# A change to a kernel

A Trainium2 kernel in Tile. Each change is traced through the code before it is run; then its result is given, and at the end why.

## The inputs

From the reference program:

~~~python
kernel_name = 'mk_decoder_preln_d2_seqx_r4_3b2358'
~~~

The reference program's inputs, by name, type and shape:

~~~text
x: float32 [16, 112, 512]
ctx_2048: float32 [16, 375, 512]
mask_BxSx4224_bf0: bool [16, 112, 1056]
L0_attn_weight_qkv: float32 [768, 512]
L0_attn_weight_proj: float32 [512, 512]
L0_xattn_ln_w: float32 [512]
L0_xattn_ln_b: float32 [512]
L0_xattn_wq: float32 [2048, 512]
L0_xattn_wq_scale: float32 []
L0_xattn_q_in_scale: float32 [512]
L0_xattn_wqx: float32 [2048, 512]
L0_xattn_wqx_scale: float32 []
L0_xattn_qx_in_scale: float32 [512]
L0_xattn_wk: float32 [1024, 512]
L0_xattn_wk_scale: float32 []
L0_xattn_k_in_scale: float32 [512]
L0_xattn_wv: float32 [1024, 512]
L0_xattn_wv_scale: float32 []
L0_xattn_v_in_scale: float32 [512]
L0_xattn_w_kv_x: float32 [2048, 512]
L0_xattn_qln_w: float32 [128]
L0_xattn_qln_b: float32 [128]
L0_xattn_kln_w: float32 [128]
L0_xattn_kln_b: float32 [128]
L0_xattn_qxln_w: float32 [128]
L0_xattn_qxln_b: float32 [128]
L0_xattn_kxln_w: float32 [128]
L0_xattn_kxln_b: float32 [128]
L0_xattn_wproj: float32 [512, 4096]
L0_xattn_proj_w_scale: float32 []
L0_xattn_proj_in_scale: float32 []
L0_xattn_proj_smooth: float32 [4096]
L0_ffn_gate_w: float32 [512, 8]
L0_ffn_w1: float32 [8, 512, 448]
L0_ffn_w2: float32 [8, 448, 512]
L0_ffn_w3: float32 [8, 512, 448]
L0_ffn_sw1: float32 [512, 448]
L0_ffn_sw2: float32 [448, 512]
L0_ffn_sw3: float32 [512, 448]
L0_ffn_expert_bias: float32 [8]
L1_attn_Wq: float32 [512, 512]
L1_attn_bq: float32 [512]
L1_attn_Wk: float32 [512, 512]
L1_attn_bk: float32 [512]
L1_attn_Wv: float32 [512, 512]
L1_attn_bv: float32 [512]
L1_attn_Wo: float32 [512, 512]
L1_attn_bo: float32 [512]
L1_xattn_wq: float32 [512, 512]
L1_xattn_wk: float32 [512, 512]
L1_xattn_wv: float32 [512, 512]
L1_xattn_wo: float32 [512, 512]
L1_ffn_W_up: float32 [2048, 512]
L1_ffn_W_gate: float32 [2048, 512]
L1_ffn_W_down: float32 [512, 2048]
~~~

## The kernel

This version passes the check below. Parts that the changes do not touch are left out, as marked.

~~~python
import math
from contextlib import ExitStack
import concourse.bass as bass
import concourse.tile as tile
from concourse import mybir
from concourse._compat import with_exitstack
from concourse.masks import make_identity
F32 = mybir.dt.float32
BF16 = mybir.dt.bfloat16
U16 = mybir.dt.uint16
AF = mybir.ActivationFunctionType
ALU = mybir.AluOpType
AX = mybir.AxisListType
PSUM = bass.MemoryType.PSUM
DRAM = bass.MemoryType.DRAM
P = 128
B, S, D = 16, 112, 512
SC = 375
CC = 125
NCH = 3
KC = D // P
GB = 4
NB = B // GB
NT = GB * S
E, HID = 8, 448
HC = 112
FQ = 4
SLOTS, SLOT = 4, 6144
NEG = -1.0e30
EPS = 1e-5
ROUND = 1.5 * 2.0**23
FP8_MAX = 448.0
V_LNW, V_LNB, V_INS, V_QLN, V_KLN, V_QXLN, V_KXLN, V_SMOOTH, V_BQ, V_BK, V_END = (
    0, 4, 8, 24, 26, 28, 30, 32, 64, 68, 72,
)
S_WQ, S_WK, S_WV, S_WQX, S_PIN, S_PW, S_END = 0, 1, 2, 3, 4, 5, 6
def bc(ap, shape):
    return ap.to_broadcast(shape)
class Ctx:
    pass
def chunks(slot, at, c, n, rows=P):
    return slot[:rows, at : at + c * n].rearrange("p (c n) -> p c n", c=c)
def row_stats(k, rows, t):
    nc, n = k.nc, len(rows)
    st = k.small.tile([t, n, 6], F32, tag="bn_st", name="bn_st")
    mv = k.small.tile([t, n, 2], F32, tag="bn_mv", name="bn_mv")
    rs = k.small.tile([t, n], F32, tag="bn_rs", name="bn_rs")
    for i, r in enumerate(rows):
        nc.vector.bn_stats(st[:, i, :], r)
        nc.vector.bn_aggr(mv[:, i, :], st[:, i, :])
    nc.scalar.activation(rs, mv[:, :, 1], AF.Sqrt, bias=k.eps[:t])
    nc.vector.reciprocal(rs, rs)
    return mv, rs
def normalize(k, dst, src, mv, rs, i):
    k.nc.vector.tensor_scalar(
        dst, src, mv[:, i, 0:1], rs[:, i : i + 1], ALU.subtract, ALU.mult
    )
def transposed(k, src, t):
    ps = k.psum.tile([P, KC, t], F32, tag="tr", name="ps_xt", bufs=2)
    for c in range(KC):
        k.nc.tensor.transpose(ps[:, c, :], src[:, c * P : (c + 1) * P], k.ident[:t, :t])
    return ps
def block_xt(k, wk, rows, t):
    nc = k.nc
    xt = wk.tile([P, KC, len(rows) * t], F32, tag="xt", name="xt", bufs=2)
    mv, rs = row_stats(k, rows, t)
    for i, r in enumerate(rows):
        xn = wk.tile([t, D], F32, tag="xn", name="xn", bufs=2)
        normalize(k, xn, r, mv, rs, i)
        nc.scalar.copy(xt[:, :, i * t : (i + 1) * t], transposed(k, xn, t))
    return xt
def softmax_rows(k, wk, ps, t, n, kk, scale, mask):
    nc = k.nc
    sc = wk.tile([t, n, kk], F32, tag="sm_s", name="sm_s", bufs=3)
    mx = k.small.tile([t, n], F32, tag="sm_m", name="sm_m")
    sm = k.small.tile([t, n], F32, tag="sm_d", name="sm_d")
# ... lines 77 to 80 left out
        src, scale = sc, 1.0
    else:
        src = ps
    nc.vector.tensor_reduce(mx, src, AX.X, ALU.max)
    nc.vector.tensor_tensor(sc, src, bc(mx.unsqueeze(2), [t, n, kk]), ALU.subtract)
    nc.scalar.activation(sc, sc, AF.Exp, scale=scale)
# ... lines 87 to 90 left out
def narrow_heads(k, wk, xt, t, ng, qw, q_evac, kw, k_evac, v_of, scale, mask):
    nc, n = k.nc, ng * t
    at = wk.tile([P, KC, GB * t], F32, tag="at", name="at", bufs=2)
    for g in range(KC):
        qp = k.psum.tile([P, 512], F32, tag="mm", name="ps_q", bufs=3)
# ... lines 96 to 99 left out
        qt = wk.tile([P, GB * t], F32, tag="qt", name="qt", bufs=2)
        q_evac(qt[:, :n], qp[:, :n], g)
        kp = k.psum.tile([P, 512], F32, tag="mm", name="ps_k", bufs=3)
# ... lines 103 to 113 left out
        for i in range(ng):
            tok = slice(i * t, (i + 1) * t)
            ps = k.psum.tile([t, 4, t], F32, tag="sc", name="ps_s", bufs=2)
            nc.tensor.matmul(ps, qt[:, tok], kd[:, :, tok], start=True, stop=True)
            pr = softmax_rows(k, wk, ps, t, 4, t, scale, mask)
            pt = k.psum.tile([t, 4, t], F32, tag="tr", name="ps_pt", bufs=2)
            for j in range(4):
                nc.tensor.transpose(pt[:, j, :], pr[:, j, :], k.ident[:t, :t])
            ptt = wk.tile([t, 4, t], F32, tag="ptt", name="ptt", bufs=2)
            nc.scalar.copy(ptt, pt)
            av = k.psum.tile([P, t], F32, tag="acc", name="ps_av", bufs=1)
# ... lines 125 to 131 left out
def out_rows(k, at, w, i, t, nk=KC):
    po = k.psum.tile([t, D], F32, tag="mm", name="ps_o", bufs=3)
    for c in range(nk):
        k.nc.tensor.matmul(
            po, at[:, c, i * t : (i + 1) * t], w[:, c, :], start=c == 0, stop=c == nk - 1
        )
    return po
def diagonals(k, pool, n):
    k.diag, k.n_diag = [], 0
    for i in range(2):
        kd = pool.tile([P, 4, n], F32, tag=f"kd{i}", name=f"kd{i}")
        k.nc.gpsimd.memset(kd, 0.0)
        k.diag.append(kd)
def stage_attn0(k):
    nc, slot = k.nc, k.slots["attn0", 0]
# ... lines 147 to 150 left out
    with k.tc.tile_pool(name="s1", bufs=1) as wk:
        mask = wk.tile([P, P], F32, tag="mask", name="mask")
# ... lines 153 to 162 left out
        diagonals(k, wk, GB * P)
        def keep(dst, src, *_):
            nc.scalar.copy(dst, src)
        def keep_k(dst, src, g, j):
            (nc.vector.tensor_copy if j % 2 else nc.scalar.copy)(dst, src)
        total = B * S // P
        rows = [k.x_rows[:, i, :] for i in range(total)]
        for i, row in enumerate(rows):
            nc.scalar.dma_start(out=row, in_=k.a["x_sb"][i * P : (i + 1) * P, :])
        for t0 in range(0, total, GB):
            ng = min(GB, total - t0)
            xt = block_xt(k, wk, rows[t0 : t0 + ng], P)
            vn = wk.tile([P, GB, P], F32, tag="vn", name="vn", bufs=2)
            for i in range(ng):
                pv = k.psum.tile([P, P], F32, tag="mm", name="ps_v", bufs=3)
# ... lines 178 to 198 left out
def load_residual(k):
    rows = k.x_dram.rearrange("(s b) d -> b s d", b=B)
    for b in range(B):
        k.nc.sync.dma_start(out=k.x[:, b, :], in_=rows[b])
def to_fp8(k, y, m, t):
    nc = k.nc
    nc.vector.tensor_scalar(y, y, FP8_MAX, -FP8_MAX, ALU.min, ALU.max)
    nc.vector.tensor_scalar(m.bitcast(U16), y.bitcast(U16), 0x7F80, None, ALU.bitwise_and)
    nc.vector.tensor_scalar(m, m, 2.0**-6, 1.5 * 2.0**20, ALU.max, ALU.mult)
    nc.vector.tensor_tensor(t, y, m, ALU.add)
    nc.vector.tensor_tensor(t, t, m, ALU.subtract)
def head_norm(k, wk, x, t, n):
    nc = k.nc
    mean = k.small.tile([t, n], F32, tag=f"hn_m{n}", name="hn_m")
    var = k.small.tile([t, n], F32, tag=f"hn_v{n}", name="hn_v")
    sq = wk.tile([t, n, P], F32, tag="sq", name="sq", bufs=1)
# ... lines 215 to 221 left out
    nc.gpsimd.tensor_tensor(x, x, bc(var.unsqueeze(2), [t, n, P]), ALU.mult)
def scaled_shift(k, dst, src, at):
    k.nc.scalar.activation(
        dst, src, AF.Identity, bias=k.vec[:, at + 1 : at + 2], scale=k.vec[:, at : at + 1]
    )
def project_heads(k, wk, av, acc, wp, h0, first, last):
    nc = k.nc
    y = wk.tile([P, 4, S], BF16, tag="cat_y", name="cat_y", bufs=2)
    m = wk.tile([P, 4, S], BF16, tag="cat_m", name="cat_m", bufs=2)
    t = wk.tile([P, 4, S], F32, tag="cat_t", name="cat_t", bufs=2)
    nc.vector.tensor_tensor(
        y, av, bc(k.r_smooth[:, h0 : h0 + 4].unsqueeze(2), [P, 4, S]), ALU.mult
    )
    to_fp8(k, y, m, t)
    for h in range(4):
        nc.tensor.matmul(
            acc, t[:, h, :], wp[:, h, :], start=first and h == 0, stop=last and h == 3
        )
def add_scaled(k, b, acc):
    k.nc.vector.scalar_tensor_tensor(
        k.x[:, b, :], acc, k.c_proj[:S], k.x[:, b, :], ALU.mult, ALU.add
    )
def stage_fp8_self(k):
    nc = k.nc
    slots = [k.slots["self", q] for q in range(4)]
    with k.tc.tile_pool(name="s2a", bufs=1) as wk:
        for b in range(B):
            z = k.x[:, b, :]
            for i in range(2):
                mv, rs = row_stats(k, [z], S)
                xn = wk.tile([S, D], F32, tag=f"xn{i}", name=f"xn{i}", bufs=2)
# ... lines 253 to 255 left out
            ln = wk.tile([P, KC, S], F32, tag="ln", name="ln", bufs=2)
# ... lines 257 to 260 left out
            y = wk.tile(sh, BF16, tag="xq_y", name="xq_y")
            m = wk.tile(sh, BF16, tag="xq_m", name="xq_m")
            xq = wk.tile(sh, F32, tag="xq", name="xq", bufs=2)
# ... lines 264 to 268 left out
            acc = k.psum.tile([S, D], F32, tag="acc", name="ps_acc", bufs=1)
            for q in range(4):
# ... lines 271 to 274 left out
                qk = wk.tile([S, 6, P], F32, tag="qk", name="qk", bufs=2)
                v = wk.tile([S, 2, P], F32, tag="v", name="v", bufs=2)
                pq = k.psum.tile([S, 512], F32, tag="mm", name="ps_q", bufs=3)
# ... lines 278 to 283 left out
                pkv = k.psum.tile([S, 4, P], F32, tag="mm", name="ps_kv", bufs=3)
# ... lines 285 to 297 left out
                qt = wk.tile([P, 4, S], F32, tag="qt", name="qt", bufs=2)
                kt = wk.tile([P, 2, S], F32, tag="kt", name="kt", bufs=2)
                for dst, h0, n, at in ((qt, 0, 4, V_QLN), (kt, 4, 2, V_KLN)):
                    ps = k.psum.tile([P, n, S], F32, tag="tr", name="ps_t", bufs=2)
# ... lines 302 to 304 left out
                ps = k.psum.tile([S, 4, S], F32, tag="sc", name="ps_s", bufs=2)
# ... lines 306 to 310 left out
                pt = k.psum.tile([S, 4, S], F32, tag="tr", name="ps_pt", bufs=2)
                for h in range(4):
                    nc.tensor.transpose(pt[:, h, :], pr[:, h, :], k.ident[:S, :S])
                ptt = wk.tile([S, 4, S], F32, tag="ptt", name="ptt", bufs=2)
                nc.scalar.copy(ptt, pt)
                av = k.psum.tile([P, 4, S], F32, tag="mm", name="ps_av", bufs=3)
# ... lines 317 to 325 left out
def exp_rows(k, dst, src, scale, sums):
    nc, t = k.nc, dst.shape[0]
    mx = k.small.tile([t, 1], F32, tag="ex_m", name="ex_m", bufs=4)
    nc.vector.tensor_reduce(mx, src, AX.X, ALU.max)
    nc.vector.tensor_scalar(mx, mx, -scale, None, ALU.mult)
    nc.scalar.activation(dst, src, AF.Exp, bias=mx, scale=scale, accum_out=sums)
def stage_fp8_cross(k):
    nc = k.nc
    slots = [k.slots["cross", q] for q in range(4)]
    scale = 1.0 / math.sqrt(P)
    with k.tc.tile_pool(name="s2b", bufs=1) as wk:
        for b in range(B):
            xq = wk.tile([P, KC, S], F32, tag="xq", name="xq", bufs=2)
            nc.sync.dma_start(out=xq, in_=k.xqx_dram[b])
            ct = wk.tile([P, KC, SC], F32, tag="ct", name="ct", bufs=2)
            nc.sync.dma_start(out=ct, in_=k.a["ctx_t"][b])
            acc = k.psum.tile([S, D], F32, tag="acc", name="ps_acc", bufs=1)
            for q in range(4):
# ... lines 344 to 346 left out
                qn = wk.tile([S, 4, P], F32, tag="qn", name="qn", bufs=2)
                kn = wk.tile([CC, 2 * NCH, P], F32, tag="kn", name="kn", bufs=2)
                vn = wk.tile([CC, NCH, 2, P], F32, tag="vn", name="vn", bufs=2)
                pq = k.psum.tile([S, 512], F32, tag="mm", name="ps_q", bufs=3)
# ... lines 351 to 356 left out
                for ch in range(NCH):
                    pkv = k.psum.tile([CC, 4, P], F32, tag="mm", name="ps_kv", bufs=3)
# ... lines 359 to 367 left out
                qt = wk.tile([P, 4, S], F32, tag="qt", name="qt", bufs=2)
                ps = k.psum.tile([P, 4, S], F32, tag="tr", name="ps_t", bufs=2)
# ... lines 370 to 372 left out
                kt = wk.tile([P, 2, SC], F32, tag="kt", name="kt", bufs=2)
                for g in range(2):
                    ps = k.psum.tile([P, NCH, CC], F32, tag="tr", name="ps_t", bufs=2)
# ... lines 376 to 380 left out
                sums = k.small.tile([S, 4], F32, tag="cx_s", name="cx_s")
                heads = []
                for h in range(4):
                    ps = k.psum.tile([S, SC], F32, tag="sc", name="ps_s", bufs=2)
                    nc.tensor.matmul(ps, qt[:, h, :], kt[:, h // 2, :], start=True, stop=True)
                    pr = wk.tile([S, SC], F32, tag="pr", name="pr", bufs=6)
                    exp_rows(k, pr, ps, scale, sums[:, h : h + 1])
                    heads.append(pr)
                nc.vector.reciprocal(sums, sums)
                for h in range(4):
                    nc.vector.tensor_scalar(
                        heads[h], heads[h], sums[:, h : h + 1], None, ALU.mult
                    )
                ptt = wk.tile([CC, NCH, 4, S], F32, tag="ptt", name="ptt", bufs=1)
                for ch in range(NCH):
                    pt = k.psum.tile([CC, 4, S], F32, tag="tr", name="ps_pt", bufs=2)
                    for h in range(4):
                        nc.tensor.transpose(
                            pt[:, h, :], heads[h][:, ch * CC : (ch + 1) * CC], k.ident[:S, :S]
                        )
                    nc.scalar.copy(ptt[:, ch], pt)
                av = k.psum.tile([P, 4, S], F32, tag="mm", name="ps_av", bufs=3)
                for g in range(2):
                    for ch in range(NCH):
# ... lines 405 to 408 left out
                        )
                project_heads(k, wk, av, acc, wp, 16 + 4 * q, q == 0, q == 3)
                if b == B - 1:
                    load_next(k)
            add_scaled(k, b, acc)
def gates(k, wk, xts, gt):
    nc = k.nc
    gw = wk.tile([P, KC, E], F32, tag="gw", name="gw")
    nc.sync.dma_start(out=gw, in_=k.a["L0_ffn_gate_w"].rearrange("(c p) e -> p c e", p=P))
    bias = wk.tile([S, E], F32, tag="gbias", name="gbias")
    nc.sync.dma_start(out=bias, in_=k.a["gate_bias"].partition_broadcast(S))
    sh = [S, B, E]
    new = lambda n: wk.tile(sh, F32, tag=n, name=n)
    one = lambda n: wk.tile([S, B], F32, tag=n, name=n)
    io, s, bs, eq, c, sel = (new(f"g_{n}") for n in ("io", "s", "bs", "eq", "c", "sel"))
    m, d = one("g_m"), one("g_d")
    nc.gpsimd.iota(
        io, pattern=[[0, B], [1, E]], base=0, channel_multiplier=0,
        allow_small_or_imprecise_dtypes=True,
    )
    ps = k.psum.tile(sh, F32, tag="acc", name="ps_g", bufs=1)
    for b in range(B):
        for c4 in range(KC):
            nc.tensor.matmul(
                ps[:, b, :], xts[:, c4, b * S : (b + 1) * S], gw[:, c4, :],
                start=c4 == 0, stop=c4 == KC - 1,
            )
    wide = lambda v: bc(v.unsqueeze(2), sh)
    nc.vector.tensor_reduce(m, ps, AX.X, ALU.max)
    nc.vector.tensor_tensor(s, ps, wide(m), ALU.subtract)
    nc.scalar.activation(s, s, AF.Exp)
    nc.vector.tensor_reduce(d, s, AX.X, ALU.add)
    nc.vector.reciprocal(d, d)
    nc.vector.tensor_tensor(s, s, wide(d), ALU.mult)
    nc.vector.tensor_tensor(bs, s, bc(bias.unsqueeze(1), sh), ALU.add)
    for i in range(2):
        nc.vector.tensor_reduce(m, bs, AX.X, ALU.max)
        nc.vector.tensor_tensor(eq, bs, wide(m), ALU.is_equal)
        nc.vector.scalar_tensor_tensor(c, eq, -64.0, io, ALU.mult, ALU.add)
        nc.vector.tensor_reduce(d, c, AX.X, ALU.min)
        nc.vector.tensor_tensor(eq, c, wide(d), ALU.is_equal)
        if i == 0:
            nc.vector.tensor_copy(sel, eq)
            nc.vector.scalar_tensor_tensor(bs, eq, NEG, bs, ALU.mult, ALU.add)
        else:
            nc.vector.tensor_tensor(sel, sel, eq, ALU.add)
    nc.vector.tensor_tensor(s, s, sel, ALU.mult)
    for g in range(NB):
        pt = k.psum.tile([E, NT], F32, tag="tr", name="ps_gt", bufs=2)
        for i in range(GB):
            nc.tensor.transpose(
                pt[:, i * S : (i + 1) * S], s[:, g * GB + i, :], k.ident[:S, :S]
            )
        nc.vector.tensor_copy(gt[:, g * NT : (g + 1) * NT], pt)
def stage_moe(k):
    nc = k.nc
    with k.tc.tile_pool(name="s3", bufs=1) as wk:
        xt = wk.tile([P, KC, B * S], F32, tag="xts", name="xts")
        for g in range(NB):
            rows = [k.x[:, g * GB + i, :] for i in range(GB)]
            mv, rs = row_stats(k, rows, S)
            for i in range(GB):
                b = g * GB + i
                xn = wk.tile([S, D], F32, tag="xn", name="xn", bufs=2)
                normalize(k, xn, rows[i], mv, rs, i)
                nc.scalar.copy(xt[:, :, b * S : (b + 1) * S], transposed(k, xn, S))
        pick = wk.tile([E, E, P], F32, tag="pick", name="pick")
        nc.gpsimd.memset(pick, 1.0)
        nc.gpsimd.affine_select(
            out=pick, in_=pick, pattern=[[-1, E], [0, P]], compare_op=ALU.is_equal, fill=0.0,
            base=0, channel_multiplier=1,
        )
        gt = wk.tile([E, B * S], F32, tag="gt", name="gt")
        for e in range(-1, E):
            slot = k.slots["expert", e]
            if e == 0:
                gates(k, wk, xt, gt)
            w1 = chunks(slot, 0, KC, HID)
            w3 = chunks(slot, KC * HID, KC, HID)
            w2 = chunks(slot, 2 * KC * HID, 4, D, HC)
            for g in range(NB):
                tok = slice(g * NT, (g + 1) * NT)
                xs = xt[:, :, tok]
                if e >= 0:
                    pg = k.psum.tile([P, NT], F32, tag="acc", name="ps_pg", bufs=1)
                    nc.tensor.matmul(pg, pick[:, e, :], gt[:, tok], start=True, stop=True)
                    xs = wk.tile([P, KC, NT], F32, tag="xs", name="xs", bufs=2)
                    nc.vector.tensor_tensor(
                        xs, xt[:, :, tok], bc(pg.unsqueeze(1), [P, KC, NT]), ALU.mult
                    )
                h = wk.tile([HC, 4, NT], F32, tag="h", name="h", bufs=2)
                for f in range(4):
                    cols = slice(f * HC, (f + 1) * HC)
                    p1 = k.psum.tile([HC, NT], F32, tag="sc", name="ps_1", bufs=2)
                    p3 = k.psum.tile([HC, NT], F32, tag="tr", name="ps_3", bufs=2)
                    for pp, w in ((p1, w1), (p3, w3)):
                        for c in range(KC):
                            nc.tensor.matmul(
                                pp, w[:, c, cols], xs[:, c, :], start=c == 0, stop=c == 3
                            )
                    sl = wk.tile([HC, NT], F32, tag="xn", name="sl", bufs=2)
                    nc.scalar.activation(sl, p1, AF.Silu)
                    nc.vector.tensor_tensor(h[:, f, :], sl, p3, ALU.mult)
                for i in range(GB):
                    b = g * GB + i
                    po = out_rows(k, h, w2, i, S, 4)
                    nc.vector.tensor_tensor(k.x[:, b, :], k.x[:, b, :], po, ALU.add)
            load_next(k)
def stage_attn1(k):
    nc = k.nc
    wq, wkk = (chunks(k.slots["attn1", 0], 2048 * i, KC, D) for i in range(2))
    wv, wo = (chunks(k.slots["attn1", 1], 2048 * i, KC, D) for i in range(2))
    root = 1.0 / math.sqrt(math.sqrt(32.0))
    with k.tc.tile_pool(name="s4", bufs=1) as wk:
        mask = wk.tile([S, S], F32, tag="mask", name="mask")
        nc.gpsimd.memset(mask, 0.0)
        nc.gpsimd.affine_select(
            out=mask, in_=mask, pattern=[[-1, S]], compare_op=ALU.is_ge, fill=NEG,
            base=0, channel_multiplier=1,
        )
        rows = wk.tile([S, 2, D], F32, tag="rows", name="rows")
        nc.sync.dma_start(out=rows, in_=k.a["attn1_rows"].partition_broadcast(S))
        diagonals(k, wk, NT)
        def q_evac(dst, src, g):
            nc.vector.tensor_scalar(
                dst, src, k.vec[:, V_BQ + g : V_BQ + g + 1], root, ALU.add, ALU.mult
            )
        def k_evac(dst, src, g, j):
            bias = k.vec[32 * j : 32 * j + 32, V_BK + g : V_BK + g + 1]
            nc.vector.tensor_scalar(dst, src, bias, root, ALU.add, ALU.mult)
        for g in range(NB):
            xt = block_xt(k, wk, [k.x[:, g * GB + i, :] for i in range(GB)], S)
            vn = wk.tile([S, GB, D], F32, tag="vn", name="vn")
            for i in range(GB):
                pv = out_rows(k, xt, wv, i, S)
                nc.vector.tensor_tensor(vn[:, i, :], pv, rows[:, 0, :], ALU.add)
            at = narrow_heads(
                k, wk, xt, S, GB,
                lambda c, h: wq[:, c, h * P : (h + 1) * P], q_evac,
                lambda c, h: wkk[:, c, h * P : (h + 1) * P], k_evac,
                lambda i, h, j: vn[:, i, h * P + 32 * j : h * P + 32 * j + 32],
                1.0, mask,
            )
            for i in range(GB):
                b = g * GB + i
                po = out_rows(k, at, wo, i, S)
                ob = wk.tile([S, D], F32, tag="ob", name="ob", bufs=2)
                nc.vector.tensor_tensor(ob, po, rows[:, 1, :], ALU.add)
                nc.gpsimd.tensor_tensor(k.x[:, b, :], k.x[:, b, :], ob, ALU.add)
    load_next(k)
    load_next(k)
def stage_cross1(k):
# ... lines 561 to 563 left out
    scale = 1.0 / math.sqrt(D)
    with k.tc.tile_pool(name="s5", bufs=1) as wk:
        for g in range(NB):
            xt = block_xt(k, wk, [k.x[:, g * GB + i, :] for i in range(GB)], S)
            qt = wk.tile([P, KC, NT], F32, tag="qt", name="qt")
            kt = wk.tile([P, KC, NT], F32, tag="kt", name="kt")
            for n, (dst, w) in enumerate(((qt, wq), (kt, wkk))):
                for f in range(KC):
                    pp = k.psum.tile([P, NT], F32, tag="mm", name="ps_p", bufs=3)
# ... lines 573 to 580 left out
            for i in range(GB):
                b = g * GB + i
                tok = slice(i * S, (i + 1) * S)
                ct = wk.tile([P, KC, SC], F32, tag="ct", name="ct", bufs=2)
                nc.sync.dma_start(out=ct, in_=k.a["ctx_t"][b])
                cn = wk.tile([CC, NCH, D], F32, tag="cn", name="cn", bufs=2)
# ... lines 587 to 589 left out
                vn = wk.tile([S, D], F32, tag="vn", name="vn", bufs=2)
                nc.scalar.copy(vn, out_rows(k, xt, wv, i, S))
                ps = k.psum.tile([S, SC + S], F32, tag="sc", name="ps_s", bufs=2)
# ... lines 593 to 600 left out
                pr = wk.tile([S, SC + S], F32, tag="pr", name="pr", bufs=2)
                sums = k.small.tile([S, 1], F32, tag="c1_s", name="c1_s")
# ... lines 603 to 605 left out
                pt = k.psum.tile([CC, 4, S], F32, tag="tr", name="ps_pt", bufs=2)
# ... lines 607 to 611 left out
                ptt = wk.tile([CC, 4, S], F32, tag="ptt", name="ptt", bufs=2)
                nc.scalar.copy(ptt[:, :NCH, :], pt[:, :NCH, :])
                nc.vector.tensor_copy(ptt[:S, NCH, :], pt[:S, NCH, :])
                av = k.psum.tile([P, KC, S], F32, tag="acc", name="ps_av", bufs=1)
# ... lines 616 to 624 left out
                at = wk.tile([P, KC, S], F32, tag="at", name="at", bufs=2)
# ... lines 626 to 629 left out
def stage_ffn(k):
    nc = k.nc
    slots = [k.slots["ffn", q] for q in range(FQ)]
    with k.tc.tile_pool(name="s6", bufs=1) as wk:
        sums = wk.tile([P, 3, FQ], F32, tag="sums", name="sums")
# ... lines 635 to 639 left out
        tot = wk.tile([P, 3], F32, tag="tot", name="tot")
        nc.vector.tensor_reduce(tot, sums, AX.X, ALU.add)
        ones = wk.tile([P, P], F32, tag="ones", name="ones")
        nc.gpsimd.memset(ones, 1.0)
        pt = k.psum.tile([P, 3], F32, tag="acc", name="ps_tot", bufs=1)
        nc.tensor.matmul(pt, ones, tot, start=True, stop=True)
        sc = wk.tile([P, 3], F32, tag="scale", name="scale")
        rc = wk.tile([P, 3], F32, tag="rscale", name="rscale")
        nc.vector.tensor_scalar(sc, pt, 1.0 / (4 * D * D), 1e-8, ALU.mult, ALU.add)
        nc.vector.reciprocal(rc, sc)
        def ternary(q, m):
            w = slots[q][:, 2048 * m : 2048 * (m + 1)]
            t = wk.tile([P, 2048], F32, tag="tern", name="tern", bufs=2)
            nc.vector.tensor_scalar(t, w, rc[:, m : m + 1], ROUND, ALU.mult, ALU.add)
            nc.vector.tensor_scalar(t, t, ROUND, 1.0, ALU.subtract, ALU.min)
            nc.vector.tensor_scalar(t, t, -1.0, sc[:, m : m + 1], ALU.max, ALU.mult)
            nc.gpsimd.tensor_tensor(t, t, w, ALU.subtract)
            nc.gpsimd.tensor_tensor(w, w, t, ALU.add)
        for g in range(NB):
            xt = block_xt(k, wk, [k.x[:, g * GB + i, :] for i in range(GB)], S)
            hs = []
            for q in range(FQ):
# ... lines 662 to 666 left out
                h = wk.tile([P, 4, NT], F32, tag="h", name="h", bufs=5)
                for f in range(4):
                    cols = slice(f * P, (f + 1) * P)
                    pu = k.psum.tile([P, NT], F32, tag="sc", name="ps_u", bufs=2)
                    pg = k.psum.tile([P, NT], F32, tag="tr", name="ps_g", bufs=2)
                    for pp, w in ((pu, wu), (pg, wg)):
                        for c in range(KC):
                            nc.tensor.matmul(
                                pp, w[:, c, cols], xt[:, c, :], start=c == 0, stop=c == 3
                            )
                    sl = wk.tile([P, NT], F32, tag="sl", name="sl", bufs=2)
                    nc.scalar.activation(sl, pu, AF.Silu)
                    nc.vector.tensor_tensor(h[:, f, :], sl, pg, ALU.mult)
                hs.append(h)
            if g == 0:
                for q in range(FQ):
                    ternary(q, 2)
            for i in range(GB):
                b = g * GB + i
                po = k.psum.tile([S, D], F32, tag="mm", name="ps_o", bufs=3)
                for q in range(FQ):
                    wd = chunks(slots[q], 4096, 4, D)
                    for f in range(4):
                        nc.tensor.matmul(
                            po, hs[q][:, f, i * S : (i + 1) * S], wd[:, f, :],
                            start=q == 0 and f == 0, stop=q == FQ - 1 and f == 3,
                        )
                xo = wk.tile([S, D], F32, tag="xo", name="xo", bufs=2)
                nc.vector.tensor_tensor(xo, po, k.x[:, b, :], ALU.add)
                nc.sync.dma_start(out=k.out[b], in_=xo)
def load_next(k):
    if not k.loads:
        return
    what, i = k.loads.pop(0)
    if what == "expert":
        pre, at = ("L0_ffn_w", i) if i >= 0 else ("L0_ffn_sw", slice(None))
        w1, w2, w3 = (k.a[f"{pre}{n}"][at] for n in (1, 2, 3))
        parts = [
            w1.rearrange("(c p) n -> p c n", p=P),
            w3.rearrange("(c p) n -> p c n", p=P),
            w2.rearrange("(c p) n -> p c n", p=HC),
        ]
    else:
        w = k.a[f"{what}_w"][i]
        n = w.shape[-1]
        parts = [w[:, at : min(at + 2048, n)] for at in range(0, n, 2048)]
    slot = k.wpool.tile([P, SLOT], F32, tag="slot", name=f"w_{what}", bufs=SLOTS)
    at = 0
    for src in parts:
        rows, n = src.shape[0], src.free_size()
        dst = slot[:rows, at : at + n]
        if len(src.shape) == 3:
            dst = dst.rearrange("p (c n) -> p c n", c=src.shape[1])
        k.nc.sync.dma_start(out=dst, in_=src)
        at += n
    k.slots[what, i] = slot
LOADS = (
    [("attn0", 0)]
    + [("self", q) for q in range(4)]
    + [("cross", q) for q in range(4)]
    + [("expert", e) for e in range(-1, E)]
    + [(what, i) for what in ("attn1", "cross1") for i in range(2)]
    + [("ffn", q) for q in range(FQ)]
)
STAGES = (
# ... lines 732 to 735 left out
def program(ctx: ExitStack, tc: tile.TileContext, a, out):
    nc = tc.nc
    k = Ctx()
    k.tc, k.nc, k.a, k.out, k.slots, k.loads = tc, nc, a, out, {}, list(LOADS)
    const = ctx.enter_context(tc.tile_pool(name="const", bufs=1))
    k.wpool = ctx.enter_context(tc.tile_pool(name="weights", bufs=1))
    k.small = ctx.enter_context(tc.tile_pool(name="small", bufs=3))
    k.psum = ctx.enter_context(tc.tile_pool(name="psum", bufs=1, space=PSUM))
    dram = ctx.enter_context(tc.tile_pool(name="dram", bufs=1, space=DRAM))
    k.x_dram = dram.tile([B * S, D], F32, tag="x_dram", name="x_dram")
    k.xqx_dram = dram.tile([B, P, KC, S], F32, tag="xqx_dram", name="xqx_dram")
    k.ident = const.tile([P, P], F32, tag="ident", name="ident")
    make_identity(nc, k.ident)
    k.eps = const.tile([P, 1], F32, tag="eps", name="eps")
    nc.gpsimd.memset(k.eps, EPS)
    k.vec = const.tile([P, V_END], F32, tag="vec", name="vec")
    nc.scalar.dma_start(out=k.vec, in_=a["vecs"])
    k.scal = const.tile([P, S_END], F32, tag="scal", name="scal")
    nc.scalar.dma_start(out=k.scal, in_=a["scalars"].partition_broadcast(P))
    k.r_ins = const.tile([P, 16], F32, tag="r_ins", name="r_ins")
    nc.vector.reciprocal(k.r_ins, k.vec[:, V_INS : V_INS + 16])
    k.r_smooth = const.tile([P, 32], F32, tag="r_smooth", name="r_smooth")
    nc.vector.reciprocal(k.r_smooth, k.vec[:, V_SMOOTH : V_SMOOTH + 32])
    k.c_proj = const.tile([P, 1], F32, tag="c_proj", name="c_proj")
    nc.vector.tensor_tensor(
        k.c_proj, k.scal[:, S_PIN : S_PIN + 1], k.scal[:, S_PW : S_PW + 1], ALU.mult
    )
    k.x_rows = const.tile([P, B, D], F32, tag="x", name="x")
    k.x = k.x_rows[:S]
    for _ in range(SLOTS):
        load_next(k)
    for stage in STAGES:
        stage(k)
def laid_out(i):
    import numpy as np
    c = np.ascontiguousarray
    def kxm(w):
        n, kk = w.shape
        return w.T.reshape(kk // P, P, n).transpose(1, 0, 2)
    def pack(*parts):
        return np.concatenate([w.reshape(P, -1) for w in parts], axis=1)
    qkv = i["L0_attn_weight_qkv"].reshape(4, 192, D)
    q0, k0, v0 = (qkv[:, lo:hi].reshape(-1, D) for lo, hi in ((0, 128), (128, 160), (160, 192)))
    wkv, wproj = i["L0_xattn_w_kv_x"], i["L0_xattn_wproj"]
    up, gate, down = (i[f"L1_ffn_W_{n}"] for n in ("up", "gate", "down"))
    def four(w, q):
        n = w.shape[0] // 4
        return w[n * q : n * (q + 1)]
    def self_w(q):
        return pack(
            kxm(four(i["L0_xattn_wq"], q)), kxm(four(i["L0_xattn_wk"], q)),
            kxm(four(i["L0_xattn_wv"], q)), kxm(wproj[:, 512 * q : 512 * (q + 1)]),
        )
    def cross_w(q):
        kv = np.concatenate([four(wkv[:1024], q), four(wkv[1024:], q)])
        at = 2048 + 512 * q
        return pack(kxm(four(i["L0_xattn_wqx"], q)), kxm(kv), kxm(wproj[:, at : at + 512]))
    def ffn_w(q):
        return pack(kxm(four(up, q)), kxm(four(gate, q)), kxm(down[:, 512 * q : 512 * (q + 1)]))
    cols = [i["L0_xattn_ln_w"], i["L0_xattn_ln_b"]]
    cols += [i[f"L0_xattn_{n}_in_scale"] for n in ("q", "k", "v", "qx")]
    cols += [i[f"L0_xattn_{n}ln_{x}"] for n in ("q", "k", "qx", "kx") for x in "wb"]
    cols += [i["L0_xattn_proj_smooth"], i["L1_attn_bq"], i["L1_attn_bk"]]
    scalars = ("wq_scale", "wk_scale", "wv_scale", "wqx_scale", "proj_in_scale", "proj_w_scale")
    got = {
        "x_sb": i["x"].transpose(1, 0, 2).reshape(B * S, D),
        "ctx_2048": i["ctx_2048"],
        "ctx_t": i["ctx_2048"].transpose(0, 2, 1).reshape(B, KC, P, SC).transpose(0, 2, 1, 3),
        "attn0_w": pack(kxm(q0), kxm(k0), kxm(v0), kxm(i["L0_attn_weight_proj"]))[None],
        "self_w": np.stack([self_w(q) for q in range(4)]),
        "cross_w": np.stack([cross_w(q) for q in range(4)]),
        "ffn_w": np.stack([ffn_w(q) for q in range(FQ)]),
        "vecs": np.concatenate([v.reshape(-1, P).T for v in cols], axis=1),
        "scalars": np.stack([i[f"L0_xattn_{n}"].reshape(()) for n in scalars])[None],
        "gate_bias": i["L0_ffn_expert_bias"][None],
        "attn1_rows": np.stack([i["L1_attn_bv"], i["L1_attn_bo"]])[None],
    }
    for what, names in (("attn1", "Wq Wk Wv Wo"), ("cross1", "wq wk wv wo")):
        w = [kxm(i[f"L1_{what.replace('cross', 'xattn')[:-1]}_{n}"]) for n in names.split()]
        got[f"{what}_w"] = np.stack([pack(*w[:2]), pack(*w[2:])])
    for n in ("gate_w", "w1", "w2", "w3", "sw1", "sw2", "sw3"):
        got[f"L0_ffn_{n}"] = i[f"L0_ffn_{n}"]
    return {n: c(v) for n, v in got.items()}
def kernel(**inputs):
    import numpy as np
    import concourse.bacc as bacc
    from concourse.bass_utils import run_bass_kernel_spmd
    arrays = laid_out({n: np.asarray(v) for n, v in inputs.items()})
    nc = bacc.Bacc("TRN2", target_bir_lowering=False, num_devices=1)
    a = {
        n: nc.dram_tensor(f"in_{n}", v.shape, mybir.dt.from_np(v.dtype), kind="ExternalInput").ap()
        for n, v in arrays.items()
    }
    out = nc.dram_tensor("out", (B, S, D), F32, kind="ExternalOutput").ap()
    with tile.TileContext(nc) as tc:
        program(tc, a, out)
    r = run_bass_kernel_spmd(nc, [{f"in_{n}": v for n, v in arrays.items()}], core_ids=[0])
    return r.results[0]["out"]
~~~

## The check

Each version is built for the chip and then run in the instruction-level simulator with its race detector on. The run must end, and the outputs must be finite and agree with the reference within bounds. A version can fail by a data race, a semaphore race, a deadlock, NaN or inf, wrong values, a read of memory that it has not written, or a refusal by the build. The simulator fills memory that was never written with NaN and refuses most reads of bytes that still belong to an earlier tile. Tile gives a tile its slot at its first write; tiles of one tag take their slots in the order in which the code first writes them, while other ready work may be reordered; a deadlock over slots is found when the kernel is built. The race detector takes semaphore waits and drains, with what follows from them, as order. Queue order serves between TensorE's matmuls and transposes, except in the row-tile case below; on another engine it does not order a compute instruction's write after an earlier compute instruction's read, whatever the distance. It also counts as data races, when nothing orders them, two engines on one PSUM bank and 32-partition quadrant, reads included; two matmuls from different row tiles of one tiling mode into one bank and quadrant; and two Pool instructions in which different Q7 cores both read or both write the same 16 partitions, the cores being counted from each operand's start partition. A wait on an engine's compute instruction covers its earlier compute instructions. Most reads of SBUF or PSUM bytes last written under another tensor's name are refused, padding included.

## Change 1, to the kernel above

~~~diff
--- before.py
+++ after.py
@@ -8,6 +8,7 @@
 F32 = mybir.dt.float32
 BF16 = mybir.dt.bfloat16
 U16 = mybir.dt.uint16
+I32 = mybir.dt.int32
 AF = mybir.ActivationFunctionType
 ALU = mybir.AluOpType
 AX = mybir.AxisListType
@@ -24,6 +25,8 @@
 NT = GB * S
 E, HID = 8, 448
 HC = 112
+MW = 2 * KC * HID + 4 * D
+MT = (2 * B * S + E * (P - 1)) // P
 FQ = 4
 SLOTS, SLOT = 4, 6144
 NEG = -1.0e30
@@ -411,7 +414,7 @@
                 if b == B - 1:
                     load_next(k)
             add_scaled(k, b, acc)
-def gates(k, wk, xts, gt):
+def gates(k, wk, xts):
     nc = k.nc
     gw = wk.tile([P, KC, E], F32, tag="gw", name="gw")
     nc.sync.dma_start(out=gw, in_=k.a["L0_ffn_gate_w"].rearrange("(c p) e -> p c e", p=P))
@@ -420,7 +423,7 @@
     sh = [S, B, E]
     new = lambda n: wk.tile(sh, F32, tag=n, name=n)
     one = lambda n: wk.tile([S, B], F32, tag=n, name=n)
-    io, s, bs, eq, c, sel = (new(f"g_{n}") for n in ("io", "s", "bs", "eq", "c", "sel"))
+    io, s, bs, c = (new(f"g_{n}") for n in ("io", "s", "bs", "c"))
     m, d = one("g_m"), one("g_d")
     nc.gpsimd.iota(
         io, pattern=[[0, B], [1, E]], base=0, channel_multiplier=0,
@@ -441,25 +444,187 @@
     nc.vector.reciprocal(d, d)
     nc.vector.tensor_tensor(s, s, wide(d), ALU.mult)
     nc.vector.tensor_tensor(bs, s, bc(bias.unsqueeze(1), sh), ALU.add)
+    hot, gate = [], []
     for i in range(2):
         nc.vector.tensor_reduce(m, bs, AX.X, ALU.max)
-        nc.vector.tensor_tensor(eq, bs, wide(m), ALU.is_equal)
-        nc.vector.scalar_tensor_tensor(c, eq, -64.0, io, ALU.mult, ALU.add)
+        nc.vector.tensor_tensor(c, bs, wide(m), ALU.is_equal)
+        nc.vector.scalar_tensor_tensor(c, c, -64.0, io, ALU.mult, ALU.add)
         nc.vector.tensor_reduce(d, c, AX.X, ALU.min)
+        eq, g = new(f"g_eq{i}"), one(f"g_g{i}")
         nc.vector.tensor_tensor(eq, c, wide(d), ALU.is_equal)
         if i == 0:
-            nc.vector.tensor_copy(sel, eq)
             nc.vector.scalar_tensor_tensor(bs, eq, NEG, bs, ALU.mult, ALU.add)
-        else:
-            nc.vector.tensor_tensor(sel, sel, eq, ALU.add)
-    nc.vector.tensor_tensor(s, s, sel, ALU.mult)
-    for g in range(NB):
-        pt = k.psum.tile([E, NT], F32, tag="tr", name="ps_gt", bufs=2)
-        for i in range(GB):
-            nc.tensor.transpose(
-                pt[:, i * S : (i + 1) * S], s[:, g * GB + i, :], k.ident[:S, :S]
-            )
-        nc.vector.tensor_copy(gt[:, g * NT : (g + 1) * NT], pt)
+        nc.vector.tensor_tensor(c, s, eq, ALU.mult)
+        nc.vector.tensor_reduce(g, c, AX.X, ALU.add)
+        hot.append(eq)
+        gate.append(g)
+    return hot, gate
+def prefix(k, wk, x, n, tag):
+    step, i = 1, 0
+    while step < n:
+        y = wk.tile(list(x.shape), F32, tag=f"{tag}{i % 2}", name=tag)
+        k.nc.vector.tensor_copy(y[:, :step], x[:, :step])
+        k.nc.vector.tensor_tensor(y[:, step:], x[:, step:], x[:, : n - step], ALU.add)
+        x, step, i = y, 2 * step, i + 1
+    return x
+def routes(k, wk, hot, gate):
+    nc = k.nc
+    sh = [S, B, E]
+    new = lambda n, shape, dt=F32: wk.tile(shape, dt, tag=n, name=n)
+    sel = new("g_c", sh)
+    nc.vector.tensor_tensor(sel, hot[0], hot[1], ALU.add)
+    lower, ones = new("lower", [S, S]), new("ones", [S, S])
+    nc.gpsimd.memset(ones, 1.0)
+    nc.gpsimd.affine_select(
+        out=lower, in_=ones, pattern=[[1, S]], compare_op=ALU.is_gt, fill=0.0,
+        base=0, channel_multiplier=-1,
+    )
+    within = k.psum.tile(sh, F32, tag="acc", name="ps_w", bufs=1)
+    nc.tensor.matmul(within, lower, sel, start=True, stop=True)
+    rank = new("g_s", sh)
+    nc.vector.tensor_copy(rank, within)
+    per_b = k.psum.tile(sh, F32, tag="acc", name="ps_b", bufs=1)
+    nc.tensor.matmul(per_b, ones, sel, start=True, stop=True)
+    tot = new("g_tot", sh)
+    nc.vector.tensor_copy(tot, per_b)
+    cum = prefix(k, wk, tot, B, "g_cum")
+    nc.vector.tensor_tensor(rank[:, 1:], rank[:, 1:], cum[:, : B - 1], ALU.add)
+    steps = new("g_st", [S, B])
+    nc.gpsimd.iota(
+        steps, pattern=[[P, B]], base=0, channel_multiplier=0, allow_small_or_imprecise_dtypes=True
+    )
+    over = new("g_over", [S, E, B])
+    nc.vector.tensor_tensor(
+        over, bc(cum[:, B - 1].unsqueeze(2), [S, E, B]), bc(steps.unsqueeze(1), [S, E, B]),
+        ALU.is_gt,
+    )
+    nt = new("g_nt", [S, E])
+    nc.vector.tensor_reduce(nt, over, AX.X, ALU.add)
+    end = prefix(k, wk, nt, E, "g_end")
+    first = new("g_first", [S, E])
+    nc.vector.tensor_tensor(first, end, nt, ALU.subtract)
+    tiles = new("g_ti", [S, MT])
+    nc.gpsimd.iota(
+        tiles, pattern=[[1, MT]], base=0, channel_multiplier=0, allow_small_or_imprecise_dtypes=True
+    )
+    past = new("g_past", [1, MT, E])
+    nc.vector.tensor_tensor(
+        past, bc(tiles[:1].unsqueeze(2), [1, MT, E]), bc(end[:1].unsqueeze(1), [1, MT, E]), ALU.is_ge
+    )
+    exp_f, exp_i = new("g_ef", [1, MT]), new("g_ei", [1, MT], I32)
+    nc.vector.tensor_reduce(exp_f, past, AX.X, ALU.add)
+    nc.vector.tensor_scalar(exp_i, exp_f, E - 1.0, None, ALU.min)
+    lane = new("g_lane", [S, P])
+    nc.gpsimd.iota(
+        lane, pattern=[[1, P]], base=0, channel_multiplier=0, allow_small_or_imprecise_dtypes=True
+    )
+    token = new("g_tok", [S, B])
+    nc.gpsimd.iota(
+        token, pattern=[[S, B]], base=0, channel_multiplier=1, allow_small_or_imprecise_dtypes=True
+    )
+    tab = k.psum.tile([P, 2, MT], F32, tag="acc", name="ps_tab", bufs=1)
+    slots = []
+    for i in range(2):
+        r, f, t, pos = (new(f"g_{n}{i}", [S, B]) for n in "rftp")
+        w = new("g_bs", sh)
+        nc.vector.tensor_tensor(w, hot[i], rank, ALU.mult)
+        nc.vector.tensor_reduce(r, w, AX.X, ALU.add)
+        nc.vector.tensor_tensor(w, hot[i], bc(first.unsqueeze(1), sh), ALU.mult)
+        nc.vector.tensor_reduce(f, w, AX.X, ALU.add)
+        nc.vector.tensor_scalar(t, r, -63.5, 1.0 / P, ALU.add, ALU.mult)
+        nc.vector.tensor_scalar(t, t, ROUND, ROUND, ALU.add, ALU.subtract)
+        nc.vector.scalar_tensor_tensor(pos, t, -float(P), r, ALU.mult, ALU.add)
+        nc.vector.tensor_tensor(t, t, f, ALU.add)
+        slot = new(f"g_slot{i}", [S, B], I32)
+        nc.vector.scalar_tensor_tensor(slot, t, float(P), pos, ALU.mult, ALU.add)
+        slots.append(slot)
+        what = new(f"g_what", [S, B, 2, MT])
+        at = what[:, :, 0, :]
+        nc.vector.tensor_tensor(
+            at, bc(t.unsqueeze(2), [S, B, MT]), bc(tiles.unsqueeze(1), [S, B, MT]), ALU.is_equal
+        )
+        for n, v in ((1, gate[i]), (0, token)):
+            nc.vector.tensor_tensor(
+                what[:, :, n, :], at, bc(v.unsqueeze(2), [S, B, MT]), ALU.mult
+            )
+        for g in range(NB):
+            place = wk.tile([S, GB, P], F32, tag="place", name="place", bufs=2)
+            nc.vector.tensor_tensor(
+                place, bc(pos[:, g * GB : (g + 1) * GB].unsqueeze(2), [S, GB, P]),
+                bc(lane.unsqueeze(1), [S, GB, P]), ALU.is_equal,
+            )
+            for j in range(GB):
+                b = g * GB + j
+                nc.tensor.matmul(
+                    tab, place[:, j, :], what[:, b], start=i == 0 and b == 0,
+                    stop=i == 1 and b == B - 1,
+                )
+    idx, weight = new("g_idx", [P, MT], I32), new("g_w", [P, MT])
+    nc.vector.tensor_copy(idx, tab[:, 0, :])
+    nc.vector.tensor_copy(weight, tab[:, 1, :])
+    return idx, weight, slots, exp_i
+def gather(k, dst, src, idx):
+    k.nc.gpsimd.indirect_dma_start(
+        out=dst, out_offset=None, in_=src, in_offset=bass.IndirectOffsetOnAxis(ap=idx, axis=0)
+    )
+def moe_weights(slot):
+    return (
+        chunks(slot, 0, KC, HID), chunks(slot, KC * HID, KC, HID),
+        chunks(slot, 2 * KC * HID, 4, D, HC),
+    )
+def shared_expert(k, wk, xt, g):
+    nc = k.nc
+    w1, w3, w2 = moe_weights(k.slots["shared", 0])
+    tok = slice(g * NT, (g + 1) * NT)
+    hs = []
+    for f in range(4):
+        cols = slice(f * HC, (f + 1) * HC)
+        p1 = k.psum.tile([HC, NT], F32, tag="sc", name="ps_1", bufs=2)
+        p3 = k.psum.tile([HC, NT], F32, tag="mm", name="ps_3", bufs=3)
+        for pp, w in ((p1, w1), (p3, w3)):
+            for c in range(KC):
+                nc.tensor.matmul(pp, w[:, c, cols], xt[:, c, tok], start=c == 0, stop=c == 3)
+        sl = wk.tile([P, NT], F32, tag="sl", name="sl", bufs=2)
+        h = wk.tile([P, NT], F32, tag="h", name="h", bufs=5)
+        nc.scalar.activation(sl[:HC], p1, AF.Silu)
+        nc.vector.tensor_tensor(h[:HC], sl[:HC], p3, ALU.mult)
+        hs.append(h)
+    for i in range(GB):
+        b = g * GB + i
+        po = k.psum.tile([S, D], F32, tag="mm", name="ps_o", bufs=3)
+        for f in range(4):
+            nc.tensor.matmul(
+                po, hs[f][:HC, i * S : (i + 1) * S], w2[:, f, :], start=f == 0, stop=f == 3
+            )
+        nc.vector.tensor_tensor(k.x[:, b, :], k.x[:, b, :], po, ALU.add)
+def expert_tile(k, wk, j, slot, idx, weight):
+    nc = k.nc
+    w1, w3, w2 = moe_weights(slot)
+    xg = wk.tile([P, D], F32, tag="row", name="xg", bufs=5)
+    gather(k, xg, k.xn_dram, idx[:, j : j + 1])
+    xt = wk.tile([P, KC, P], F32, tag="xgt", name="xgt", bufs=2)
+    nc.scalar.copy(xt, transposed(k, xg, P))
+    p1 = k.psum.tile([P, HID], F32, tag="sc", name="ps_1", bufs=2)
+    p3 = k.psum.tile([P, HID], F32, tag="mm", name="ps_3", bufs=3)
+    for pp, w in ((p1, w1), (p3, w3)):
+        for c in range(KC):
+            nc.tensor.matmul(pp, xt[:, c, :], w[:, c, :], start=c == 0, stop=c == 3)
+    gate = weight[:, j : j + 1]
+    sl = wk.tile([P, HID], F32, tag="sl", name="sl", bufs=2)
+    h = wk.tile([P, HID], F32, tag="h", name="h", bufs=5)
+    nc.scalar.activation(sl, p1, AF.Silu, scale=gate)
+    nc.vector.scalar_tensor_tensor(h, p3, gate, sl, ALU.mult, ALU.mult)
+    ps = k.psum.tile([HC, 4, P], F32, tag="tr", name="ps_ht", bufs=2)
+    for f in range(4):
+        nc.tensor.transpose(ps[:, f, :], h[:, f * HC : (f + 1) * HC], k.ident)
+    ht = wk.tile([HC, 4, P], F32, tag="ht", name="ht", bufs=2)
+    nc.vector.tensor_copy(ht, ps)
+    po = k.psum.tile([P, D], F32, tag="mm", name="ps_y", bufs=3)
+    for f in range(4):
+        nc.tensor.matmul(po, ht[:, f, :], w2[:, f, :], start=f == 0, stop=f == 3)
+    y = wk.tile([P, D], F32, tag="row", name="y", bufs=5)
+    nc.scalar.copy(y, po)
+    nc.scalar.dma_start(out=k.y_dram[j * P : (j + 1) * P, :], in_=y)
 def stage_moe(k):
     nc = k.nc
     with k.tc.tile_pool(name="s3", bufs=1) as wk:
@@ -469,51 +634,34 @@
             mv, rs = row_stats(k, rows, S)
             for i in range(GB):
                 b = g * GB + i
-                xn = wk.tile([S, D], F32, tag="xn", name="xn", bufs=2)
+                xn = wk.tile([P, D], F32, tag="row", name="xn", bufs=5)[:S]
                 normalize(k, xn, rows[i], mv, rs, i)
+                nc.scalar.dma_start(out=k.xn_dram[b * S : (b + 1) * S, :], in_=xn)
                 nc.scalar.copy(xt[:, :, b * S : (b + 1) * S], transposed(k, xn, S))
-        pick = wk.tile([E, E, P], F32, tag="pick", name="pick")
-        nc.gpsimd.memset(pick, 1.0)
-        nc.gpsimd.affine_select(
-            out=pick, in_=pick, pattern=[[-1, E], [0, P]], compare_op=ALU.is_equal, fill=0.0,
-            base=0, channel_multiplier=1,
-        )
-        gt = wk.tile([E, B * S], F32, tag="gt", name="gt")
-        for e in range(-1, E):
-            slot = k.slots["expert", e]
-            if e == 0:
-                gates(k, wk, xt, gt)
-            w1 = chunks(slot, 0, KC, HID)
-            w3 = chunks(slot, KC * HID, KC, HID)
-            w2 = chunks(slot, 2 * KC * HID, 4, D, HC)
-            for g in range(NB):
-                tok = slice(g * NT, (g + 1) * NT)
-                xs = xt[:, :, tok]
-                if e >= 0:
-                    pg = k.psum.tile([P, NT], F32, tag="acc", name="ps_pg", bufs=1)
-                    nc.tensor.matmul(pg, pick[:, e, :], gt[:, tok], start=True, stop=True)
-                    xs = wk.tile([P, KC, NT], F32, tag="xs", name="xs", bufs=2)
-                    nc.vector.tensor_tensor(
-                        xs, xt[:, :, tok], bc(pg.unsqueeze(1), [P, KC, NT]), ALU.mult
-                    )
-                h = wk.tile([HC, 4, NT], F32, tag="h", name="h", bufs=2)
-                for f in range(4):
-                    cols = slice(f * HC, (f + 1) * HC)
-                    p1 = k.psum.tile([HC, NT], F32, tag="sc", name="ps_1", bufs=2)
-                    p3 = k.psum.tile([HC, NT], F32, tag="tr", name="ps_3", bufs=2)
-                    for pp, w in ((p1, w1), (p3, w3)):
-                        for c in range(KC):
-                            nc.tensor.matmul(
-                                pp, w[:, c, cols], xs[:, c, :], start=c == 0, stop=c == 3
-                            )
-                    sl = wk.tile([HC, NT], F32, tag="xn", name="sl", bufs=2)
-                    nc.scalar.activation(sl, p1, AF.Silu)
-                    nc.vector.tensor_tensor(h[:, f, :], sl, p3, ALU.mult)
-                for i in range(GB):
-                    b = g * GB + i
-                    po = out_rows(k, h, w2, i, S, 4)
-                    nc.vector.tensor_tensor(k.x[:, b, :], k.x[:, b, :], po, ALU.add)
+        hot, gate = gates(k, wk, xt)
+        idx, weight, slots, expert = routes(k, wk, hot, gate)
+        for g in range(NB // 2):
+            shared_expert(k, wk, xt, g)
+        k.order = [n for n in range(SLOTS) if n != k.order[k.turn]]
+        for j in range(MT):
+            e = nc.sync.value_load(expert[:, j : j + 1], min_val=0, max_val=E - 1)
+            slot = new_slot(k, "expert")
+            nc.sync.dma_start(
+                out=slot[:, : MW], in_=k.a["moe_w"][bass.ds(e, 1)].rearrange("o p n -> (o p) n")
+            )
+            expert_tile(k, wk, j, slot, idx, weight)
+        for g in range(NB // 2, NB):
+            shared_expert(k, wk, xt, g)
+        for _ in range(3):
             load_next(k)
+        rest = [k.order[(k.turn + 1 + n) % 3] for n in range(3)]
+        k.order, k.turn = [n for n in range(SLOTS) if n not in rest] + rest, -1
+        for b in range(B):
+            for slot in slots:
+                y = wk.tile([P, D], F32, tag="row", name="yg", bufs=5)[:S]
+                gather(k, y, k.y_dram, slot[:, b : b + 1])
+                nc.vector.tensor_tensor(k.x[:, b, :], k.x[:, b, :], y, ALU.add)
+        load_next(k)
 def stage_attn1(k):
     nc = k.nc
     wq, wkk = (chunks(k.slots["attn1", 0], 2048 * i, KC, D) for i in range(2))
@@ -694,37 +842,28 @@
                 xo = wk.tile([S, D], F32, tag="xo", name="xo", bufs=2)
                 nc.vector.tensor_tensor(xo, po, k.x[:, b, :], ALU.add)
                 nc.sync.dma_start(out=k.out[b], in_=xo)
+def new_slot(k, what):
+    k.turn = (k.turn + 1) % len(k.order)
+    return k.wpool.tile([P, SLOT], F32, tag=f"slot{k.order[k.turn]}", name=f"w_{what}")
 def load_next(k):
     if not k.loads:
         return
     what, i = k.loads.pop(0)
-    if what == "expert":
-        pre, at = ("L0_ffn_w", i) if i >= 0 else ("L0_ffn_sw", slice(None))
-        w1, w2, w3 = (k.a[f"{pre}{n}"][at] for n in (1, 2, 3))
-        parts = [
-            w1.rearrange("(c p) n -> p c n", p=P),
-            w3.rearrange("(c p) n -> p c n", p=P),
-            w2.rearrange("(c p) n -> p c n", p=HC),
-        ]
-    else:
-        w = k.a[f"{what}_w"][i]
-        n = w.shape[-1]
-        parts = [w[:, at : min(at + 2048, n)] for at in range(0, n, 2048)]
-    slot = k.wpool.tile([P, SLOT], F32, tag="slot", name=f"w_{what}", bufs=SLOTS)
+    w = k.a[f"{what}_w"][i]
+    n = w.shape[-1]
+    parts = [w[:, at : min(at + 2048, n)] for at in range(0, n, 2048)]
+    slot = new_slot(k, what)
     at = 0
     for src in parts:
-        rows, n = src.shape[0], src.free_size()
-        dst = slot[:rows, at : at + n]
-        if len(src.shape) == 3:
-            dst = dst.rearrange("p (c n) -> p c n", c=src.shape[1])
-        k.nc.sync.dma_start(out=dst, in_=src)
+        n = src.shape[1]
+        k.nc.sync.dma_start(out=slot[:, at : at + n], in_=src)
         at += n
     k.slots[what, i] = slot
 LOADS = (
     [("attn0", 0)]
     + [("self", q) for q in range(4)]
     + [("cross", q) for q in range(4)]
-    + [("expert", e) for e in range(-1, E)]
+    + [("shared", 0)]
     + [(what, i) for what in ("attn1", "cross1") for i in range(2)]
     + [("ffn", q) for q in range(FQ)]
 )
@@ -737,12 +876,15 @@
     nc = tc.nc
     k = Ctx()
     k.tc, k.nc, k.a, k.out, k.slots, k.loads = tc, nc, a, out, {}, list(LOADS)
+    k.order, k.turn = list(range(SLOTS)), -1
     const = ctx.enter_context(tc.tile_pool(name="const", bufs=1))
     k.wpool = ctx.enter_context(tc.tile_pool(name="weights", bufs=1))
     k.small = ctx.enter_context(tc.tile_pool(name="small", bufs=3))
     k.psum = ctx.enter_context(tc.tile_pool(name="psum", bufs=1, space=PSUM))
     dram = ctx.enter_context(tc.tile_pool(name="dram", bufs=1, space=DRAM))
     k.x_dram = dram.tile([B * S, D], F32, tag="x_dram", name="x_dram")
+    k.xn_dram = dram.tile([B * S, D], F32, tag="xn_dram", name="xn_dram")
+    k.y_dram = dram.tile([MT * P, D], F32, tag="y_dram", name="y_dram")
     k.xqx_dram = dram.tile([B, P, KC, S], F32, tag="xqx_dram", name="xqx_dram")
     k.ident = const.tile([P, P], F32, tag="ident", name="ident")
     make_identity(nc, k.ident)
@@ -813,8 +955,13 @@
     for what, names in (("attn1", "Wq Wk Wv Wo"), ("cross1", "wq wk wv wo")):
         w = [kxm(i[f"L1_{what.replace('cross', 'xattn')[:-1]}_{n}"]) for n in names.split()]
         got[f"{what}_w"] = np.stack([pack(*w[:2]), pack(*w[2:])])
-    for n in ("gate_w", "w1", "w2", "w3", "sw1", "sw2", "sw3"):
-        got[f"L0_ffn_{n}"] = i[f"L0_ffn_{n}"]
+    def expert_w(w1, w3, w2):
+        w2 = np.pad(w2.reshape(4, HC, D).transpose(1, 0, 2), ((0, P - HC), (0, 0), (0, 0)))
+        return pack(kxm(w1.T), kxm(w3.T), w2)
+    w1, w2, w3, sw1, sw2, sw3 = (i[f"L0_ffn_{n}"] for n in ("w1", "w2", "w3", "sw1", "sw2", "sw3"))
+    got["L0_ffn_gate_w"] = i["L0_ffn_gate_w"]
+    got["shared_w"] = expert_w(sw1, sw3, sw2)[None]
+    got["moe_w"] = np.stack([expert_w(w1[e], w3[e], w2[e]) for e in range(E)])
     return {n: c(v) for n, v in got.items()}
 def kernel(**inputs):
     import numpy as np
~~~

### Trace

1. The diff, hunk by hunk.
- Constants: `I32`; `MW = 2*4*448 + 4*512 = 5632`; `MT = (2*1792 + 8*127)//128 = 4600//128 = 35`.
- `gates`: drops `gt` and its transposes, returns one-hot tiles `g_eq0/1` and gate values `g_g0/1`.
- `prefix`, `routes`: routing tables on VectorE, GpSimd and TensorE; PSUM tag `acc`; SBUF tags `g_*`, `place`, `lower`, `ones`.
- `gather`, `moe_weights`, `shared_expert`, `expert_tile`: indirect DMAs from `xn_dram` and `y_dram`; PSUM tags `sc`, `mm`, `tr`; SBUF tags `row`, `sl`, `h`, `xgt`, `ht`.
- `stage_moe`: shared expert for two groups, 35 expert tiles with weights loaded at run time, the other two groups, then `load_next` calls and the combining gathers.
- `new_slot`, `load_next`: one tag `slot` with four buffers becomes four tags `slot0..slot3`, one buffer each, chosen by `k.order` and `k.turn`.
- `LOADS`: nine expert entries become one `("shared", 0)`.
- `program`, `laid_out`: `k.order`, `k.turn`, two DRAM tiles; packed `shared_w` and `moe_w`.

2. `gates`. `c` is reused for the equality, then `s * eq`. Each write follows the reads of the previous use, all on tiles that Tile tracks. `eq` and `g` get distinct tags per `i`, so `hot[0]` survives the second trip. `bs` is masked after `eq` is formed. This closes.

3. `prefix`. For n = 16 the steps are 1, 2, 4, 8, with tags 0, 1, 0, 1. On trip 2, `y` takes tag 0 while `x` is tag 1; the earlier tag 0 tile was last read on trip 1. Both `y[:, :step]` and `y[:, step:]` are written, so nothing unwritten is read. This closes.

4. `routes`, tag reuse. `new("g_c", sh)`, `new("g_s", sh)` and `new("g_bs", sh)` retake single buffers of `gates`. Is anything of `gates` read later under them? The returned values are only `hot` and `gate`, so the older tiles have all their readers earlier in the code. The three `acc` tiles `ps_w`, `ps_b`, `ps_tab` are each evacuated before the next, except that `tab` stays open over 32 matmuls; no other `acc` tile is taken meanwhile. Each matmul writes the same 70 columns, with `start` only at `i == 0 and b == 0`, which is what the Trainium skill asks of an accumulation group. This closes.

5. Ranks. With r = 0, `(0 - 63.5)/128 = -0.496` rounds to 0; with r = 127, 0.496 rounds to 0; with r = 128, 0.504 rounds to 1. The tile index and `pos` are right. The sum of ceilings is at most 35, so `MT` suffices. Unused rows of `idx` are 0, a legal row, with weight 0. This closes.

6. Weights. `expert_w` pads w2 from 112 to 128 rows, so `shared_w[0]` and each `moe_w[e]` are [128, 5632]. `slot[:, : MW]` is fully written, and `w2` reads only 112 rows of it. `load_next` cuts the 5632 columns into 2048, 2048, 1536. This closes.

7. Now the slots. `new_slot` begins with `k.turn = -1` and order [0, 1, 2, 3]. How many loads come before `stage_moe`?
- `for _ in range(SLOTS): load_next(k)` gives attn0 in slot0, self 0 in slot1, self 1 in slot2, self 2 in slot3.
- `stage_fp8_self` starts with `k.slots["self", q] for q in range(4)`, so self 3 must be loaded before it: slot0. The call is in unprinted lines, but the lookup forces it.
- `stage_fp8_cross` starts with the same lookup for `cross`, so four more must be done: cross 0 in slot1, 1 in slot2, 2 in slot3, 3 in slot0. At least nine loads are done.
- Inside its `for q in range(4)`, the printed `if b == B - 1:` / `load_next(k)` runs four times on the last `b`. These pop `("shared", 0)` into slot1, attn1 0 into slot2, attn1 1 into slot3, cross1 0 into slot0.

The count of 13 agrees with the old list: 13 + 9 in the old `stage_moe` + 2 in `stage_attn1` + 2 later = 26, the old length of `LOADS`. The diff leaves those four calls alone, although the new list holds only one shared entry.

8. In `stage_moe`, `k.order = [n for n in range(SLOTS) if n != k.order[k.turn]]`. After 13 loads `k.turn` is 0, so `k.order[k.turn]` is slot0, the slot of cross1 0, and not of the shared expert. The new order is [1, 2, 3] with `k.turn` 0.
- j = 0: turn 1, `slot2`, held by attn1 0.
- j = 1: turn 2, `slot3`, held by attn1 1.
- j = 2: turn 0, `slot1`, held by the shared weights, which the second `shared_expert` loop after all 35 tiles still reads.

9. Can the j = 0 tile get `slot2`? Its tag has one buffer. The attn1 0 tile was first written by `load_next` in `stage_fp8_cross`, earlier in the code, so it takes the buffer first. Its readers are `wq` and `wkk` in `stage_attn1`, and its release needs them. They work on `xt = block_xt(k, wk, [k.x[:, ...]])`, hence on `k.x` after `stage_moe`. That `k.x` comes from `gather(k, y, k.y_dram, slot[:, b : b + 1])`, and `y_dram` is written by `expert_tile`, which for j = 0 needs the `slot2` weights. The cycle is: expert load waits for the attn1 release, attn1 waits for `k.x`, `k.x` waits for the expert tile. Slot1 closes a second cycle at j = 2, through the later `shared_expert` reads. Reordering cannot help, because both edges are data dependences.

10. Remaining places. More loads in the unprinted lines would not help: a fifth load ahead of `stage_moe` would only move a later stage's tile further. PSUM tags total 2 + 3 + 2 + 1 = 8 banks, as before. `idx` is an int32 [P, 1] column, issued from GpSimd, which the Trainium skill names for indirect DMA. `k.xn_dram` is fully written by 16 row stores before the gathers, and `y_dram` by 35 tiles, which cover every routed slot. No operand among these shows a build refusal.

11. Forecast: the four `load_next` calls kept in `stage_fp8_cross` fill slots 2, 3 and 0 with weights of later stages, and the expert ring excludes the wrong slot. The first expert load waits on a tile whose readers depend on that load. This holds on every schedule, and the build should report a deadlock over slots before any simulation.

Verdict before the run: it deadlocks (chance of passing: 4 in 100).

### Result

The version deadlocked.

~~~text
DeadlockException: Deadlock detected!
Tile w_ffn_19857 (needed by I-19858, InstDMACopy from kernel.py::859) is waiting for a slot of tag 'slot0' of pool 'weights' (bufs=1); all of that tag's slots are held by w_cross1_17127.
Tile w_expert_17750 (needed by I-17751, InstDMACopy from kernel.py::649) is waiting for a slot of tag 'slot2' of pool 'weights' (bufs=1); all of that tag's slots are held by w_attn1_16835.
If the tiles on a line above must be live at the same time, raise bufs= for their tag or give some of them another tag.
  line 977, in kernel: with tile.TileContext(nc) as tc:
~~~

## Trying a fix

Steps 7 to 9 found this fault: `w_expert_17750` waits for `slot2`, held by `w_attn1_16835`. The `w_ffn_19857` line, `slot0` under `w_cross1_17127`, follows from the same three surplus calls. `stage_fp8_cross` must load only `("shared", 0)`, leaving `k.turn` on its slot.

~~~diff
--- before.py
+++ after.py
@@ -412,5 +412,5 @@
                         )
                 project_heads(k, wk, av, acc, wp, 16 + 4 * q, q == 0, q == 3)
-                if b == B - 1:
+                if b == B - 1 and q == 0:
                     load_next(k)
             add_scaled(k, b, acc)
~~~

Ten loads precede `stage_moe`, so `k.turn` is 1 and the shared weights own slot1. The expert ring is slots 0, 2, 3. After 35 tiles, attn1 takes 2 and 3, cross1 takes 0 and 1, and each ffn load follows a finished reader; 10 + 4 + 2 + 2 = 18 entries. Risks are a hidden fault in routing or the indirect DMAs, and SBUF in `s3`, about 207 of 208 KiB by a rough count. The slot cycle itself should be gone. Chance of passing: 82 in 100.

The patched version passed the check.

The run confirms that the patch cures the fault, in the simulator and not on a chip, and that `s3` fits. It adds no order and drops no part of the change; the attn1 0, attn1 1 and cross1 0 loads now come after the expert tiles in the code. The "18 entries" rest on left-out lines for the loads before `stage_fp8_cross` and the last two. No other printed place needs mending.

## Why change 1 failed

The deciding rule, that a tile takes its slot at its first write, comes from the check's text; that the slot is still held when the expert tile asks for it comes from the message. Before the change, the single `slot` tag rotated through four buffers in use order, so the four early loads were shared and experts 0 to 2, all used next.

On a chip. The build stops while the instructions are being ordered, so no program exists and nothing reaches a chip.

The trace in hindsight. The forecast of the deadlock was right. Steps 7 to 9 decided it. Step 9 is false in "both edges are data dependences": the expert load waits for a slot, not for data. The `slot1` cycle also runs through tag order, since the later `shared_expert` reads nothing that the expert tiles produce and takes `sc` and `mm` tiles after them; the message does not name that cycle, and the patched version lacks it because its ring omits `slot1`. Step 7 rested on left-out lines for five loads, inferred from the `k.slots` lookups; the `slot2` holder agrees. The patched version's pass settles the routing, padding and gather questions of steps 2 to 6 and 10 in the simulator.

To carry over. When a load list is shortened, or the tags or order that give its tiles their slots are changed, recount every remaining prefetch call and list which tile holds each slot when the next tiles first ask for it, and whether its readers depend on those tiles.
